# A change to a kernel

A Trainium2 kernel in raw Bass. Each change is traced through the code before it is run; then its result is given, and at the end why.

## The inputs

From the reference program:

~~~python
kernel_name = 'mk_xattn_ffn_d2_seqx_r8_369f1e'
~~~

The reference program's inputs, by name, type and shape:

~~~text
x: float32 [32, 64, 128]
ctx_1024: float32 [32, 64, 128]
mask_Bx1x1xS2_ff0: float32 [32, 1, 1, 64]
L0_xattn_w_q: float32 [128, 128]
L0_xattn_b_q: float32 [128]
L0_xattn_w_k: float32 [128, 128]
L0_xattn_b_k: float32 [128]
L0_xattn_w_v: float32 [128, 128]
L0_xattn_b_v: float32 [128]
L0_xattn_w_o: float32 [128, 128]
L0_xattn_b_o: float32 [128]
L0_ffn_shared_gate: float32 [128, 352]
L0_ffn_shared_up: float32 [128, 352]
L0_ffn_shared_down: float32 [352, 128]
L0_ffn_routed_gate: float32 [7, 128, 352]
L0_ffn_routed_up: float32 [7, 128, 352]
L0_ffn_routed_down: float32 [7, 352, 128]
L0_ffn_Wr: float32 [128, 7]
L0_ffn_routing_bias: float32 [7]
L1_xattn_tgt_bias: float32 [1, 1, 64, 64]
L1_xattn_src_wq: float32 [128, 128]
L1_xattn_src_bq: float32 [128]
L1_xattn_src_wk: float32 [128, 128]
L1_xattn_src_bk: float32 [128]
L1_xattn_src_wv: float32 [128, 128]
L1_xattn_src_bv: float32 [128]
L1_xattn_src_wo: float32 [128, 128]
L1_xattn_src_bo: float32 [128]
L1_xattn_tgt_wq: float32 [128, 128]
L1_xattn_tgt_bq: float32 [128]
L1_xattn_tgt_wk: float32 [128, 128]
L1_xattn_tgt_bk: float32 [128]
L1_xattn_tgt_wv: float32 [128, 128]
L1_xattn_tgt_bv: float32 [128]
L1_xattn_tgt_wo: float32 [128, 128]
L1_xattn_tgt_bo: float32 [128]
L1_xattn_lstm_w: float32 [384, 512]
L1_xattn_lstm_b: float32 [512]
L1_xattn_ffn_w1: float32 [128, 512]
L1_xattn_ffn_b1: float32 [512]
L1_xattn_ffn_w2: float32 [512, 128]
L1_xattn_ffn_b2: float32 [128]
L1_ffn_wg: float32 [128, 8]
L1_ffn_w1: float32 [8, 128, 512]
L1_ffn_b1: float32 [8, 512]
L1_ffn_w2: float32 [8, 512, 128]
L1_ffn_b2: float32 [8, 128]
~~~

## The kernel

This version passes the check below. Parts that the changes do not touch are left out, as marked.

~~~python
from contextlib import ExitStack
import concourse.bass as bass
import numpy as np
from concourse import mybir
F32 = mybir.dt.float32
U32 = mybir.dt.uint32
I32 = mybir.dt.int32
F32R = mybir.dt.float32r
ALU = mybir.AluOpType
ACT = mybir.ActivationFunctionType
AX = mybir.AxisListType
P = 128
D = 128
B, S = 32, 64
T = B * S
NT = T // P
H, DK = 16, 8
RG = 4
HR = H // RG
NC = H // 2
# ... lines 21 to 28 left out
NF = DFF // P
# ... lines 30 to 37 left out
GRP = T // 512
# ... lines 39 to 43 left out
NU0, NU1 = NT, 2 * NT
# ... lines 45 to 50 left out
C_BQ, C_BK, C_BV = [0, 3, 6], [1, 4, 7], [2, 5, 8]
C_BO1, C_BO2 = 9, 10
C_LB, C_F1, C_B1 = 11, 15, 19
N_COLS = C_B1 + E1 * NF
def wait(eng, sem, value):
    if isinstance(value, int) and value <= 0:
        return
    eng.wait_ge(sem, value)
# ... lines 59 to 81 left out
def known(v, *values):
    return isinstance(v, int) and v in values
def build(nc, io, out):
    with ExitStack() as ctx:
# ... lines 86 to 93 left out
        X = sb("X", [P, NT, D])
        xnT = sb("xnT", [P, T])
# ... lines 96 to 108 left out
        xn = [big[:, 5120 + i * 512:5632 + i * 512].rearrange("p (t d) -> p t d", t=4) for i in range(2)]
# ... lines 110 to 115 left out
        kvs = [sb(f"kvs{i}", [P, P]) for i in range(2)]
        qT = [sb(f"qT{i}", [P, P]) for i in range(2)]
# ... lines 118 to 125 left out
        xo = [sb(f"xo{i}", [P, D]) for i in range(2)]
        wat = sb("wat", [P, 12, D])
# ... lines 128 to 130 left out
        lw = sb("lw", [P, 3, 4 * P])
# ... lines 132 to 135 left out
        cols = sb("cols", [P, N_COLS])
        rows = sb("rows", [P, 2, D])
# ... lines 138 to 147 left out
        before = small[:, 0:NR * NR]
# ... lines 149 to 166 left out
        lwo = [sb(f"lwo{u}", [P, 4 * P]) for u in range(2)]
# ... lines 168 to 175 left out
        earlier = sb("earlier", [P, P])
# ... lines 177 to 184 left out
        both = spent[:, 20 * P:20 * P + 2 * NT].rearrange("p (i u) -> p i u", u=2)
# ... lines 186 to 190 left out
        w2s = sb("w2s", [P, E1, NF, D])
        hE = [sb("hE0", [P, NF, CAP]), sb("hE1", [P, NF, 64 + CAP])]
        xn_last = hE[1][:, :, :].rearrange("p c t -> p (c t)")[:, 0:512].rearrange("p (t d) -> p t d", t=4)
        SC = psum("SC", [P, RG, 512])
        PJ = psum("PJ", [P, 512])
        PT = psum("PT", [P, 2, 512])
        MI = psum("MI", [P, 512])
        TPB = [MI, PJ]
        def y_bank(e, j):
            return SC[:, j, 0:P] if e == E1 - 1 else TPB[e % 2][:, j * P:j * P + P]
        names = """x_loaded consts_loaded expert_w_loaded attn_w_loaded moe0_w_loaded late_w_loaded lstm_w_loaded b2r_loaded warm_ready
# ... lines 202 to 208 stand in the diff
            gate_done gu_done silu_done h_done down_done acc_done
            gates_done o_gate_done first_tanh tanh_done o_done ab_done c_done tc_done h_ready
            f_done relu_done f2_done f_added rows_transposed rows_evacuated last_evacuated rows_logits rows_copied lead_ready
            gate_step gexp_ready onehot_ready hot_turned hot_copied sums_done sums_copied count_done block_ready token_kept both_ready lane_ready both_summed home_ready gate_kept rows_stored pool_newton
            xin_transposed xin_copied e1_done e1_relu_a e1_relu_v e2_done y_biased y_ready
            out_stored""".split()
        s = {n: sem(n) for n in names}
        kv_loaded = [sem(f"kv_loaded{i}") for i in range(2)]
        xin_loaded = [sem(f"xin_loaded{i}") for i in range(E1)]
        y_written = sem("y_written")
        N_CONST, N_ATTN, N_MOE, N_LATE, N_LSTM = 10, 1, 5, 6, 2
        block = ctx.enter_context(nc.Block())
        @block.sync
        def _(sp):
            sp.dma_start(X[:, :, :], io["x"].rearrange("(i p) d -> p i d", p=P)).then_inc(s["x_loaded"], 16)
            for dst, src in ((ident, "ident"), (cols, "cols"), (hm, "hm"), (small, "small"), (rows, "rows"),
                             (rb, "rb"), (sooner, "sooner"), (wr, "wr"), (wg1, "wg1"), (token, "token")):
                sp.dma_start(dst[:].rearrange("p a b -> p (a b)") if len(dst.shape) == 3 else dst[:, :],
                             io[src]).then_inc(s["consts_loaded"], 16)
            sp.dma_start(wat[:, :, :], io["wat"]).then_inc(s["attn_w_loaded"], 16)
            def ctx_tile(i, p):
                sp.dma_start(kvs[p][:, :], io["ctxT"][:, bass.ds(i * P, P)]).then_inc(kv_loaded[p], 16)
            def load0(n, p):
# ... lines 232 to 248 stand in the diff
                             (tb[0:64, :], io["tb"]), (tb[64:128, :], io["tb"]), (same_b[:, :], io["same_b"])):
                sp.dma_start(dst, src).then_inc(s["late_w_loaded"], 16)
            def ctx_again(i):
                wait(sp, s["proj_done"], NU0 + 2 * i - 1)
                ctx_tile(i, 0)
            def expert_weights(e):
                sp.dma_start(w1s[:, bass.ds(e, 1), :].rearrange("p a f -> p (a f)"),
                             io["e1w1"][bass.ds(e * P, P), :]).then_inc(s["expert_w_loaded"], 16)
                sp.dma_start(w2s[:, bass.ds(e, 1), :, :].rearrange("p a c d -> p (a c) d"),
                             io["e1w2"][bass.ds(e * DFF, DFF), :].rearrange("(c p) d -> p c d", p=P)
# ... lines 259 to 261 left out
            for dst, src in ((b2r[:, :, :], "b2r"), (earlier[:, :], "earlier"), (sums, "sums"), (base, "base"),
                             (limit, "limit"),
                             (lanes, "lanes"), (blocks, "blocks")):
                sp.dma_start(dst, io[src]).then_inc(s["b2r_loaded"], 16)
# ... lines 266 to 268 left out
            sp.dma_start(x_mid.rearrange("(i p) d -> p i d", p=P), X[:, :, :]).then_inc(s["x_mid_stored"], 16)
# ... lines 270 to 273 left out
            sp.wait_ge(s["ln_xn"], 3 * GRP)
            x_steps = x_mid.rearrange("(b i l) d -> l b i d", b=B, l=4)
            for l in range(4):
                sp.dma_start(X[32 * l:32 * l + 32, :, :], x_steps[l]).then_inc(s["x_mid_loaded"], 16)
# ... lines 278 to 283 left out
            for a, (lo, hi) in enumerate(GROUPS):
# ... lines 285 to 288 left out
                sp.wait_ge(s["ln_xn"], 3 * GRP + a + 1)
# ... lines 290 to 293 left out
            for l in range(4):
                sp.dma_start(out_steps[l], X[32 * l:32 * l + 32, :, :]).then_inc(s["out_stored"], 16)
# ... lines 296 to 298 left out
        def _(pool):
# ... lines 300 to 311 left out
            pool.wait_ge(s["consts_loaded"], 16 * N_CONST)
            def scaled(ap, factor):
                link(pool.tensor_scalar(ap, ap, factor, None, ALU.mult))
            for a in range(3):
                scaled(cols[:, C_BQ[a]:C_BQ[a] + 1], QSCALE)
            link(pool.tensor_tensor(cols[:, C_BO1:C_BO1 + 1], cols[:, C_BO1:C_BO1 + 1], cols[:, C_BO2:C_BO2 + 1],
                                    ALU.add))
# ... lines 319 to 333 stand in the diff
                ins.then_inc(s["pool_newton"], 1)
                pool.wait_ge(s["pool_newton"], tiny[0])
            def mean_of(a, b):
                m, n = mean[:, a:b], nw[:, a:b]
                nlink(pool.tensor_tensor(m, st[:, a:b, 1], st[:, a:b, 4], ALU.add))
                nlink(pool.tensor_scalar(m, m, 0.5, None, ALU.mult))
                nlink(pool.tensor_tensor(n, st[:, a:b, 1], st[:, a:b, 4], ALU.subtract))
                nlink(pool.tensor_tensor(n, n, n, ALU.mult))
                nlink(pool.tensor_scalar(n, n, 0.25, None, ALU.mult))
            def variance_of(a, b):
                v, n, r = var[:, a:b], nw[:, a:b], rstd[:, a:b]
                nlink(pool.tensor_tensor(v, st[:, a:b, 2], st[:, a:b, 5], ALU.add))
                nlink(pool.tensor_scalar(v, v, 1.0 / D, EPS, ALU.mult, ALU.add))
                nlink(pool.tensor_tensor(v, v, n, ALU.add))
                nlink(pool.tensor_scalar(r.bitcast(I32), v.bitcast(I32), -0.5, float(0x5F3759DF), ALU.mult, ALU.add))
            def refine_of(a, b):
                v, n, r = var[:, a:b], nw[:, a:b], rstd[:, a:b]
                nlink(pool.tensor_tensor(n, r, r, ALU.mult))
                nlink(pool.tensor_tensor(n, n, v, ALU.mult))
                nlink(pool.tensor_scalar(n, n, -0.5, 1.5, ALU.mult, ALU.add))
                nlink(pool.tensor_tensor(r, n, r, ALU.mult))
            def rows_of(dst, a, lo, hi):
                for t in range(lo, hi):
                    i = a + t
                    last = pool.tensor_scalar(dst[:, t, :], X[:, i, :], mean[:, i:i + 1], rstd[:, i:i + 1],
# ... lines 359 to 364 stand in the diff
                    mean_of(0, 4)
                elif n == 6:
                    variance_of(0, 4)
                    refine_of(0, 4)
                elif n == 7:
                    refine_of(0, 4)
                    refine_of(0, 4)
                elif n == 8:
                    rows_of(xn[0], 0, 0, 2)
                elif n == 9:
                    rows_of(xn[0], 0, 2, 4)
            def resid2(e):
                for u, (w, parts) in enumerate(((wg, wgP), (wu, wuP))):
                    resid(2 * e + u, u)
                    src, hi, lo = w[:, bass.ds(e, 1), :].rearrange("p a k -> p (a k)"), *(
                        part[:, bass.ds(e * HID, HID)] for part in parts)
                    pool.tensor_copy(hi, src).then_inc(s["w_rounded"], 1)
                    pool.wait_ge(s["w_rounded"], 2 * e + u + 1)
                    pool.tensor_tensor(lo, src, hi, ALU.subtract).then_inc(s["w_split"], 1)
                    first_rows(2 * e + u)
            pool.sem_inc(s["resid_done"], 2)
            for e in range(NU0 // 2):
                resid2(e)
            for q in range(1, GRP):
                pool.wait_ge(s["ln_evacuated"], GRP + q + 1)
                pool.tensor_tensor(*(a[:, q * 512:q * 512 + 512] for a in (xP[1], xnT, xP[0])), ALU.subtract
                                   ).then_inc(s["x_split"], 1)
            pool.wait_ge(s["late_w_loaded"], 16 * N_LATE)
            pool.wait_ge(s["fold_done"], 2)
            pool.wait_ge(s["lstm_w_loaded"], 16 * N_LSTM)
# ... lines 395 to 398 left out
            pool.sem_inc(s["prep_done"], 1)
            pool.wait_ge(s["ln_evacuated"], 2 * GRP + 1)
            def kv_copy(i):
                pool.wait_ge(s["proj_done"], NU0 + 2 * i)
                pool.tensor_copy(kvs[1][:, :], xnT[:, bass.ds(i * P, P)]).then_inc(s["kv_copied"], 1)
            def mask_copy(i, p):
                wait(pool, s["scores_done"], NU0 + 2 * i - 3 if not known(i, 0, 1) else 0)
                pool.tensor_copy(mrow[p][:, :], msk[:, bass.ds(i, 1), :].rearrange("p a s -> p (a s)")
                                 ).then_inc(s["mask_ready"], 1)
            def tile(i, p):
                if known(i, NT - 5):
                    pool.wait_ge(s["ln_evacuated"], 3 * GRP)
# ... lines 411 to 413 left out
                pool.tensor_copy(xtm.rearrange("p (t b) -> p b t", b=B)[:, bass.ds(2 * i, 2), :],
                                 xnT[:, bass.ds(i * P, P)].rearrange("p (b t) -> p b t", b=2)).then_inc(s["xtm_copied"], 1)
# ... lines 416 to 419 left out
            pool.wait_ge(s["ln_stats"], 3 * NT)
# ... lines 421 to 435 left out
            pool.tensor_copy(both[:, :, 0:1], token[:, :].unsqueeze(2)).then_inc(s["token_kept"], 1)
            pool.wait_ge(s["token_kept"], 1)
            pool.wait_ge(s["block_ready"], 1)
            pool.tensor_tensor(both_at, in_block.unsqueeze(3).broadcast_to([P, NT, NQ, 2]),
                               both.unsqueeze(2).broadcast_to([P, NT, NQ, 2]), ALU.mult).then_inc(s["both_ready"], 1)
            pool.wait_ge(s["rows_stored"], 2 * 64 * len(GROUPS))
            pool.wait_ge(s["home_ready"], 1)
            def gathers(e):
                for q, r, _, _ in parts_of(e):
                    if r == 0:
                        pool.indirect_dma_start(xin[q], None, rows_in,
                                                bass.IndirectOffsetOnAxis(ap=home[:, q:q + 1], axis=0),
                                                bounds_check=T - 1, oob_is_err=False).then_inc(xin_loaded[e], 16)
            def scatters(e):
                for j, (q, _, _, w) in enumerate(parts_of(e)):
                    if e % 2 == 1 or w == P:
                        pool.wait_ge(s["y_ready"], 3 * e + j + 1)
                        pool.indirect_dma_start(out, bass.IndirectOffsetOnAxis(ap=home[:, q:q + 1], axis=0),
                                                xin[q][:, D:2 * D], None, bounds_check=T - 1, oob_is_err=False
# ... lines 455 to 460 left out
                    gathers(e + AHEAD)
                scatters(e)
        @block.tensor
        def _(pe):
            def keep_warm(bank, n):
                for _ in range(n):
# ... lines 467 to 477 stand in the diff
            def route_logits(g):
                pe.wait_ge(s["ln_evacuated"], GRP + g + 1)
                for t in range(4):
                    o, i = 32 * g + 8 * t, 4 * g + t
                    last = pe.matmul(PJ[:, o:o + 8], xnT[:, i * P:i * P + P], wr[:, :], start=True, stop=True)
                last.then_inc(s["logits_done"], 1)
            def proj(a, n, i, p):
                if a == 0 or a == 1:
                    cnt = (NU0 // 2 + i + 1) if a == 1 else None
                    if a == 1:
                        pe.wait_ge(kv_loaded[0], 16 * cnt)
                    elif isinstance(n, int):
                        pe.wait_ge(kv_loaded[p], 16 * (n // 2 + 1))
                    else:
                        pe.wait_ge(kv_loaded[p], 8 * (n - p) + 16)
                else:
                    pe.wait_ge(s["kv_copied"], i + 1)
                wait(pe, s["kexp_ready"], n)
                xt = xnT[:, bass.ds(i * P, P)]
                pe.matmul(PJ[:, 0:P], wat[:, 4 * a + 1, :], xt, start=True, stop=True)
                pe.matmul(PJ[:, P:2 * P], wat[:, 4 * a + 2, :], kvs[p][:, :], start=True, stop=True)
                pe.matmul(PJ[:, 2 * P:3 * P], kvs[p][:, :], wat[:, 4 * a + 3, :], start=True, stop=True
                          ).then_inc(s["proj_done"], 1)
            def scores(n, p, read_sem, read_count, masked=None, tile=None):
                pe.wait_ge(s["q_ready"], n + 1)
                pe.wait_ge(s["kexp_ready"], n + 1)
                wait(pe, s[read_sem], read_count)
                if masked is not None:
                    pe.wait_ge(s["mask_ready"], tile + 1)
                    for r in range(RG):
                        for b in range(2):
                            pe.matmul(SC[S * b:S * b + S, r, 0:HR * S], sel[32 * r:32 * r + 2, S * b:S * b + S],
                                      mrow[masked][32 * r:32 * r + 2, :].unsqueeze(1).broadcast_to([2, HR, S]),
                                      start=True, stop=False)
                for r in range(RG):
                    for b in range(2):
                        last = pe.matmul(SC[S * b:S * b + S, r, 0:HR * S], qT[p][32 * r:32 * r + 32, S * b:S * b + S],
                                         kexp[p][32 * r:32 * r + 32, :, S * b:S * b + S], start=(masked is None), stop=True)
                last.then_inc(s["scores_done"], 1)
            def probs_t(n, p):
                wait(pe, s["pt_copied"], 2 * n)
                pe.wait_ge(s["exp_done"], n + 1)
                for h in range(2):
                    for c in range(4):
                        last = pe.transpose(PT[:, h, c * P:c * P + P], sc[p][:, 8 * h + 2 * c:8 * h + 2 * c + 2, :],
                                            ident[:, :])
                    last.then_inc(s["pt_done"], 1)
            def pv(n, p, v):
                pe.wait_ge(s["v_copied"], n + 1)
                for c in range(NC):
                    if c % 4 == 0:
                        pe.wait_ge(s["pt_copied"], 2 * n + 1 + c // 4)
                    for b in range(2):
                        last = pe.matmul(MI[S * b:S * b + S, 18 * c:18 * c + 18], PTs[p][:, c, S * b:S * b + S],
                                         vblk[v][:, c, b, :, :], start=True, stop=True)
                last.then_inc(s["pv_done"], 1)
# ... lines 534 to 547 stand in the diff
                pe.matmul(MI[:, P:2 * P], oT[p][:, :], wat[:, 0, :], start=True, stop=True).then_inc(s["wo_done"], 1)
            def step0(n, v):
                p = v % 2
                if not known(n, 0):
                    probs_t(n - 1, 1 - p)
                if not known(n, NU0 - 1):
                    scores(n + 1, 1 - p, "soft_done", n + 1)
                if not known(n, 0, 1):
                    pe.wait_ge(s["norm_done"], n - 1)
# ... lines 557 to 564 stand in the diff
                    pv(n - 1, 1 - p, (v - 1) % 4)
# ... lines 566 to 578 stand in the diff
            probs_t(NU0 - 1, 1)
            pe.wait_ge(s["norm_done"], NU0 - 1)
            out0(NU0 - 3, 1)
            out_t(NU0 - 2, 0)
            route_logits(0)
            pe.wait_ge(s["soft_done"], NU0)
            pe.wait_ge(s["moe0_w_loaded"], 16 * N_MOE)
            pe.wait_ge(s["x0_split"], 1)
            for q in range(GRP):
                wait(pe, s["x_split"], q)
# ... lines 589 to 594 left out
                def down(e):
                    pe.wait_ge(s["h_done"], q * NCH + LAST[e] + 1)
                    pe.wait_ge(s["acc_done"], q * E0 + e + 1)
                    for t in range(4):
                        for c, (_, w) in enumerate(CH):
                            h = hD[e // QUAD] if e % QUAD == QUAD - 1 and c == 2 else hT[e % 2][:, c, :]
                            last = pe.matmul(PT[:, e % 2, t * P:t * P + P], h[0:w, t * P:t * P + P],
                                             wd[0:w, e, c, :], start=(c == 0), stop=(c == 2))
                    last.then_inc(s["down_done"], 1)
                for a, (e, c) in enumerate(CHUNKS):
                    wait(pe, s["h_done"], q * NCH + a - 1)
# ... lines 606 to 611 left out
                    if q == 0 and a == 0:
                        pe.wait_ge(s["ot_copied"], NU0 - 1)
                        pe.wait_ge(s["xo_ready"], NU0 - 2)
# ... lines 615 to 623 left out
                    if q == 0 and a == 17:
                        pe.wait_ge(s["xo_ready"], NU0)
                        rows_turned(GRP + 1, MI)
                    elif q == 0 and a == 19:
                        pe.wait_ge(s["ln_evacuated"], GRP + 2)
# ... lines 629 to 632 left out
                    elif q == 0 and a == 21:
                        pe.wait_ge(s["ln_evacuated"], GRP + 3)
# ... lines 635 to 639 left out
                    elif q and a == 17:
                        pe.wait_ge(s["ln_evacuated"], 2 * GRP + q - 1)
                        rows_turned(2 * GRP + q - 1, MI)
                    elif q == GRP - 1 and a == 18:
                        pe.wait_ge(s["ln_evacuated"], 2 * GRP + 1)
# ... lines 645 to 652 left out
            def step1(m, v, i):
# ... lines 654 to 663 left out
                if known(m, BIAS_COLS):
                    pe.wait_ge(s["prep_done"], 2)
                    pe.wait_ge(s["kexp_ready"], n + 3)
# ... lines 667 to 671 left out
                if isinstance(m, int) and 0 <= m - LAST_ROWS < 4:
                    pe.wait_ge(s["kexp_ready"], n + 3)
                    pe.wait_ge(s["ln_xn"], 3 * GRP)
# ... lines 675 to 677 left out
                if known(m, LAST_ROWS + 5):
                    pe.wait_ge(s["ln_evacuated"], 3 * GRP)
# ... lines 680 to 684 left out
            pe.wait_ge(s["ln_evacuated"], 3 * GRP - 1)
# ... lines 686 to 696 left out
            pe.wait_ge(s["soft_done"], NA)
# ... lines 698 to 732 left out
            def rows_t(a, lo, hi):
                pe.wait_ge(s["ln_xn"], 3 * GRP + a + 1)
                wait(pe, s["rows_copied"], a)
# ... lines 736 to 746 left out
            def lstm_step(k, kp, j, more):
# ... lines 748 to 777 left out
                if k >= 2:
                    if j == 0:
                        wait(pe, s["f_added"], k - 2)
                    ffn_out(k - 2, j, PT[:, 0, 0:P])
                if k >= 1:
                    wait(pe, s["relu_done"], 4 * (k - 1) + j)
# ... lines 784 to 812 left out
            pe.transpose(PT[:, 0, 0:P], hot, ident[:, :]).then_inc(s["hot_turned"], 1)
# ... lines 814 to 820 left out
            pe.matmul(PJ[:, 0:P], earlier[:, :], all_in, start=False, stop=True).then_inc(s["count_done"], 1)
            def expert_in(e, p):
                pe.wait_ge(xin_loaded[e], 32 if e % 2 else 48)
                wait(pe, s["xin_copied"], e - 1)
# ... lines 825 to 827 left out
            def expert_mid(e, p, chunks):
                pe.wait_ge(s["xin_copied"], e + 1)
                for c in chunks:
                    if c % 2 == 0:
                        wait(pe, s["e1_relu_a"], 2 * e - 1 + c // 2)
                    else:
                        wait(pe, s["e1_relu_v"], 2 * e - 1 + c // 2)
                    pe.matmul(SC[:, c, 0:CAP], w1s[:, e, c * P:c * P + P], xsT[p][:, :], start=True, stop=True
                              ).then_inc(s["e1_done"], 1)
            def expert_out(e, p, j):
                pe.wait_ge(s["e1_relu_a"], 2 * e + 2)
                pe.wait_ge(s["e1_relu_v"], 2 * e + 2)
                wait(pe, s["y_ready"], 3 * e - 3)
                _, r, _, w = parts_of(e)[j]
# ... lines 842 to 855 left out
            keep_warm(SC[:, 1, :], 13)
            pe.wait_ge(s["both_ready"], 1)
            for i in range(NT):
                if i % 4 == 0:
                    pe.wait_ge(s["lane_ready"], i // 4 + 1)
                last = pe.matmul(MI[:, 0:2 * NQ], at_lane[:, i, :], both_at[:, i, :, :], start=(i == 0), stop=(i == NT - 1))
            last.then_inc(s["both_summed"], 1)
            keep_warm(SC[:, 3, :], BURST)
# ... lines 864 to 871 left out
        def _(act):
            act.wait_ge(s["warm_ready"], 1)
            act.activation(rs[0][:, 0:1], warm[:, 0:1], ACT.Exp)
            act.wait_ge(s["prep_done"], 1)
            def rows_kept(m, bank):
                q = m % GRP
                act.wait_ge(s["ln_transposed"], m + 1)
                if GRP <= m < 2 * GRP:
# ... lines 880 to 890 stand in the diff
                        last = act.activation(vblk[v][64 * h:64 * h + 64, :, b, h, 0:DK], src[:, :, h, :], ACT.Copy)
                last.then_inc(s["v_copied"], 1)
            def exp(n, p):
                act.wait_ge(s["soft_done"], n + 1)
                act.activation(sc[p][:, :, :], sc[p][:, :, :], ACT.Exp).then_inc(s["exp_done"], 1)
            def pt_copy(n, p):
                for h in range(2):
                    act.wait_ge(s["pt_done"], 2 * n + 1 + h)
                    act.activation(PTs[p][:, 4 * h:4 * h + 4, :], PT[:, h, :].rearrange("p (c t) -> p c t", c=4),
                                   ACT.Copy).then_inc(s["pt_copied"], 1)
            def ot_copy(a, n, p):
                act.wait_ge(s["ot_done"], n + 1)
                act.activation(oT[p][:, :], MI[:, 0:P], ACT.Identity, bias=cols[:, C_BV[a]:C_BV[a] + 1]
                               ).then_inc(s["ot_copied"], 1)
            def otm_copy(n, u, i):
                act.wait_ge(s["ot_done"], n + 1)
# ... lines 907 to 914 stand in the diff
                act.activation(xo[p][:, :], MI[:, P:2 * P], ACT.Copy).then_inc(s["xo_ready"], 1)
            def step0(n, v):
                p = v % 2
# ... lines 918 to 923 stand in the diff
                    ot_copy(0, n - 2, p)
# ... lines 925 to 939 stand in the diff
            pt_copy(NU0 - 1, 1)
            ot_copy(0, NU0 - 2, 0)
            xo_copy(NU0 - 3, 1)
            def route_exp(a, b, count):
                act.wait_ge(s["route_step"], count)
                act.activation(r1[:, a:b, 0:NR], r1[:, a:b, 0:NR], ACT.Exp, scale=-1.0).then_inc(s["sig_ready"], 1)
            route_exp(0, 4, 2)
            for q in range(GRP):
                for a in range(NCH):
# ... lines 949 to 955 left out
                    elif q == 0 and a in (18, 20):
                        rows_kept(GRP + (a - 16) // 2, MI)
                    elif q == 1 and a == 0:
                        rows_kept(GRP + 3, MI)
                    elif q == 1 and a == 5:
                        route_exp(4, NT, ROUTE_STEPS + 2)
                    elif q and a == 18:
                        rows_kept(2 * GRP + q - 1, MI)
# ... lines 964 to 966 left out
            def step1(m, v, i):
                n, p = NU0 + m, v % 2
                if isinstance(m, int) and 0 <= m - LAST_ROWS - 1 < 4:
                    o = (11 + m - LAST_ROWS) * P
                    act.wait_ge(s["proj_done"], n + 3)
                    last = act.activation(xnT[:, o:o + P], PJ[:, 384:512], ACT.Copy)
                    if m == LAST_ROWS + 4:
                        last.then_inc(s["ln_evacuated"], 1)
# ... lines 975 to 986 left out
            def g_copy(k, kp, g, bank):
                act.wait_ge(s["g_done"], BLK * k + g + 1)
                act.activation(G[kp][:, :, g, :], bank[:, 0:P].rearrange("p (t b) -> p t b", t=BLK), ACT.Identity,
                               bias=l_bias[:, g:g + 1]).then_inc(s["g_copied"], 1)
# ... lines 991 to 994 left out
            def lstm_pair(g, more):
                for kp in range(2):
                    for j in range(BLK):
# ... lines 998 to 1004 left out
                        else:
# ... lines 1006 to 1009 left out
                            act.activation(th[u][:, 3, :], [MI, PJ][u][:, 0:B], ACT.Tanh).then_inc(s["o_done"], 1)
# ... lines 1011 to 1013 left out
                        act.activation(tc[u][:, :], c2[u][:, :], ACT.Tanh, scale=0.5).then_inc(s["tc_done"], 1)
# ... lines 1015 to 1028 left out
            act.activation(xnT[:, 11 * P:15 * P], PT[:, 1, :], ACT.Copy).then_inc(s["rows_evacuated"], 1)
            act.wait_ge(s["hot_turned"], 1)
            act.activation(r4[:, :, :].rearrange("p i e -> p (i e)"), PT[:, 0, 0:P], ACT.Copy).then_inc(s["hot_copied"], 1)
            act.wait_ge(s["gate_step"], 6)
            act.activation(r1[:, :, :], r1[:, :, :], ACT.Exp).then_inc(s["gexp_ready"], 1)
            def xin_copy(e, p):
                act.wait_ge(s["xin_transposed"], e + 1)
                act.activation(xsT[p][:, :], PT[:, p, 0:CAP], ACT.Copy).then_inc(s["xin_copied"], 1)
            def relus(e, p):
                wait(act, s["e2_done"], 3 * e - 3)
                for c in (0, 2):
                    act.wait_ge(s["e1_done"], NF * e + c + 1)
                    act.activation(hE[p][:, c, 64 * p:64 * p + CAP], SC[:, c, 0:CAP], ACT.Relu,
                                   bias=cols[:, bass.ds(C_B1 + NF * e + c, 1)]).then_inc(s["e1_relu_a"], 1)
# ... lines 1043 to 1048 left out
        def _(dve):
            dve.wait_ge(s["x_loaded"], 16)
            newton = [0]
            def link(ins):
                newton[0] += 1
                ins.then_inc(s["ln_newton"], 1)
                dve.wait_ge(s["ln_newton"], newton[0])
# ... lines 1056 to 1060 left out
            def variance(a, b):
                link(dve.tensor_tensor(var[:, a:b], st[:, a:b, 2], st[:, a:b, 5], ALU.add))
                link(dve.scalar_tensor_tensor(var[:, a:b], var[:, a:b], 1.0 / D, nw[:, a:b], ALU.mult, ALU.add))
                link(dve.tensor_scalar(var[:, a:b], var[:, a:b], EPS, None, ALU.add))
            def first_guess(a, b):
                link(dve.tensor_scalar(guess[:, a:b], var[:, a:b].bitcast(I32), 1, None, ALU.logical_shift_right))
                link(dve.tensor_scalar(rstd[:, a:b].bitcast(I32), guess[:, a:b], -1.0, float(0x5F3759DF), ALU.mult,
                                       ALU.add))
            def refine(a, b):
                link(dve.scalar_tensor_tensor(nw[:, a:b], rstd[:, a:b], -0.5, rstd[:, a:b], ALU.mult, ALU.mult))
                link(dve.tensor_tensor(nw[:, a:b], nw[:, a:b], var[:, a:b], ALU.mult))
                link(dve.scalar_tensor_tensor(rstd[:, a:b], nw[:, a:b], 1.5, rstd[:, a:b], ALU.add, ALU.mult))
            def rsqrt(a, b):
                moments(a, b)
                variance(a, b)
                first_guess(a, b)
                for _ in range(3):
                    refine(a, b)
            def stats(a, b):
                for i in range(a, b):
                    dve.bn_stats(st[:, i, :], X[:, i, :]).then_inc(s["ln_stats"], 1)
            def normalise(m):
                wait(dve, s["ln_transposed"], m - 1)
                for t in range(4):
                    i = 4 * (m % GRP) + t
                    last = dve.tensor_scalar(xn[m % 2][:, t, :], X[:, i, :], mean[:, i:i + 1], rstd[:, i:i + 1],
# ... lines 1087 to 1096 stand in the diff
            def soft(a, n, p, i):
                dve.wait_ge(s["scores_done"], n + 1)
                ps = SC[:, :, 0:HR * S].rearrange("p r (j k) -> p r j k", j=HR)
                t = sc[p][:, :, :]
                t4 = t.rearrange("p (r j) k -> p r j k", r=RG)
                if a < 2:
                    dve.tensor_reduce(mx[p][:, :].rearrange("p (r j) -> p r j", r=RG), ps, AX.X, ALU.max
                                      ).then_inc(s["max_done"], 1)
                    wait(dve, s["pt_done"], 2 * (n - 1))
                    dve.wait_ge(s["max_done"], n + 1)
                    dve.tensor_tensor(t4, ps, mx[p][:, :].rearrange("p (r j) -> p r j", r=RG).unsqueeze(3).broadcast_to(
                        [P, RG, HR, S]), ALU.subtract).then_inc(s["soft_done"], 1)
                else:
                    wait(dve, s["pt_done"], 2 * (n - 1))
                    dve.tensor_tensor(t4, ps, tb[:, :].unsqueeze(1).broadcast_to([P, H, S]).rearrange("p (r j) k -> p r j k", r=RG), ALU.add
                                      ).then_inc(s["biased_done"], 1)
                    dve.wait_ge(s["biased_done"], i + 1)
                    dve.tensor_reduce(mx[p][:, :], t, AX.X, ALU.max).then_inc(s["max_done"], 1)
                    dve.wait_ge(s["max_done"], n + 1)
                    dve.tensor_tensor(t, t, mx[p][:, :].unsqueeze(2).broadcast_to([P, H, S]), ALU.subtract
                                      ).then_inc(s["soft_done"], 1)
            def norm(n, p):
                dve.wait_ge(s["pv_done"], n + 1)
                o = MI[:, 0:18 * NC].rearrange("p (h d) -> p h d", h=H)
                dve.reciprocal(rs[p][:, :].unsqueeze(2), o[:, :, DK:DK + 1]).then_inc(s["recip_done"], 1)
                dve.wait_ge(s["recip_done"], n + 1)
# ... lines 1123 to 1136 stand in the diff
                if not known(n, 0, 1):
                    norm(n - 2, p)
                if n < NU0 - 2:
                    front(0, n + 2, p)
                if n == 7:
                    dve.wait_ge(s["resid_done"], 2 + 4)
                    stats(0, 4)
# ... lines 1144 to 1146 left out
            dve.wait_ge(s["ln_evacuated"], GRP + 1)
            dve.tensor_tensor(*(a[:, 0:512] for a in (xP[1], xnT, xP[0])), ALU.subtract).then_inc(s["x0_split"], 1)
# ... lines 1149 to 1153 left out
            def route(a, b, count, part):
                pr = r2[:, a:b, 0:NR]
                flat = rbf[:, a:b, :, :].rearrange("p i e j -> p i (e j)")
                if part == 0:
                    dve.wait_ge(s["logits_done"], b // 4)
                    dve.tensor_copy(lg[:, a:b, :], PJ[:, 8 * a:8 * b].rearrange("p (i e) -> p i e", e=8)
# ... lines 1160 to 1184 left out
            def root_of(a, b, at):
                if at == 10:
                    dve.wait_ge(s["ln_stats"], NT + b if a == 4 and b == NT else 2 * NT + b)
# ... lines 1188 to 1194 left out
            def between(q, a):
                if q == 0:
# ... lines 1197 to 1200 left out
                    if a in (6, 8, 9):
                        i = {6: 4, 8: 8, 9: 12}[a]
                        dve.wait_ge(s["resid_done"], 2 + i + 4)
# ... lines 1204 to 1221 left out
            for q in range(GRP):
                def acc(e):
# ... lines 1224 to 1226 left out
                    if e == 0:
                        x4 = X[:, 4 * q:4 * q + 4, :].rearrange("p a d -> p (a d)")
                        dve.tensor_tensor(x4, PT[:, e % 2, :], x4, ALU.add).then_inc(s["acc_done"], 1)
                        return
                    for t in range(4):
                        xt = X[:, 4 * q + t, :]
# ... lines 1233 to 1261 left out
            def step1(m, v, i):
# ... lines 1263 to 1267 left out
                if known(m, BIAS_COLS + 1):
                    dve.wait_ge(s["v_copied"], n + 3)
# ... lines 1270 to 1276 left out
            def add_tile(i, bank):
                dve.wait_ge(s["f2_done"], i + 1)
                xt = X[:, i, :]
                dve.tensor_tensor(xt, bank, xt, ALU.add).then_inc(s["f_added"], 1)
            def tile_stats(i):
                dve.wait_ge(s["f_added"], i + 1)
                dve.bn_stats(st[:, i, :], X[:, i, :]).then_inc(s["ln_stats"], 1)
# ... lines 1284 to 1286 left out
            def copy_logits(a):
                lo, hi = GROUPS[a]
                src = PT[:, 1, :] if a < 3 else SC[:, 0, :]
# ... lines 1290 to 1292 left out
            def of_group(a, lo, hi, r):
                if r == 2:
                    dve.wait_ge(s["ln_stats"], 3 * NT + hi)
# ... lines 1296 to 1304 left out
                elif r == 10:
                    for i in range(lo + 2, hi):
                        last = row(i)
                    last.then_inc(s["ln_xn"], 1)
                elif r == 11:
                    dve.wait_ge(s["rows_transposed"], a + 1)
                    dve.tensor_copy(xnT[:, lo * P:hi * P], PT[:, 1, 0:(hi - lo) * P]).then_inc(s["rows_evacuated"], 1)
                elif r == 14:
                    copy_logits(a)
            def first_copy(g):
                dve.wait_ge(s["first_tanh"], g + 1)
                dve.tensor_scalar(G[0][:, :, g, :], SC[:, g, 0:P].rearrange("p (t b) -> p t b", t=BLK), l_bias[:, g:g + 1],
                                  None, ALU.add).then_inc(s["g_copied"], 1)
            dve.wait_ge(s["x_mid_loaded"], 64)
            for t in range(S):
# ... lines 1320 to 1338 left out
                dve.scalar_tensor_tensor(Hall[:, t, :], th[u][:, 3, :], 1.0,
                                         tc[u][:, :], ALU.add, ALU.mult).then_inc(s["h_ready"], 1)
                if t < NT // 2:
                    x2 = X[:, 2 * t:2 * t + 2, :]
                    dve.tensor_tensor(x2, x2, rows[:, 1:2, :].broadcast_to([P, 2, D]), ALU.add).then_inc(s["b2_added"], 1)
# ... lines 1344 to 1357 left out
            dve.wait_ge(s["ln_stats"], 4 * NT)
# ... lines 1359 to 1361 left out
            last.then_inc(s["ln_xn"], 1)
            dve.wait_ge(s["rows_transposed"], 4)
            dve.tensor_copy(xnT[:, 15 * P:NT * P], PJ[:, 0:P]).then_inc(s["last_evacuated"], 1)
# ... lines 1365 to 1383 left out
            dve.tensor_copy(sums_in, MI[:, 0:2 * P]).then_inc(s["sums_copied"], 1)
# ... lines 1385 to 1396 left out
            dve.tensor_tensor(in_block, v2[:, :].unsqueeze(2).broadcast_to([P, NT, NQ]),
                              blocks.unsqueeze(1).broadcast_to([P, NT, NQ]), ALU.is_equal).then_inc(s["block_ready"], 1)
# ... lines 1399 to 1405 left out
            dve.tensor_scalar(home[:, :].unsqueeze(2), summed[:, :, 0:1], NO_TOKEN, None, ALU.add).then_inc(s["home_ready"], 1)
            dve.tensor_copy(gate[:, :].unsqueeze(2), summed[:, :, 1:2]).then_inc(s["gate_kept"], 1)
            def relu(e, p, c):
                wait(dve, s["e2_done"], 3 * e - 3)
# ... lines 1410 to 1419 left out
            def finished(e):
                dve.wait_ge(s["y_biased"], 3 * e + 3)
                for j, (q, r, _, w) in enumerate(parts_of(e)):
                    y = xin[q][r:r + w, D:2 * D]
                    dve.wait_ge(s["e2_done"], 3 * e + (j + 1 if e == E1 - 1 else 3))
                    dve.scalar_tensor_tensor(y, y_bank(e, j)[r:r + w, :], gate[r:r + w, q:q + 1], y,
                                             ALU.mult, ALU.add).then_inc(s["y_ready"], 1)
# ... lines 1427 to 1451 left out
    for first in range(0, E0, QUAD):
# ... lines 1453 to 1515 left out
~~~

## The check

Each version is built for the chip and then run in the instruction-level simulator with its race detector on. The run must end, and the outputs must be finite and agree with the reference within bounds. A version can fail by a data race, a semaphore race, a deadlock, NaN or inf, wrong values, a read of memory that it has not written, or a refusal by the build. The simulator fills memory that was never written with NaN and refuses most reads of bytes that still belong to an earlier tile.

## Change 1, to the kernel above

~~~diff
--- before.py
+++ after.py
@@ -202,7 +202,7 @@
             prep_done prep_step
             ln_stats ln_newton ln_xn ln_transposed ln_evacuated logits_done logits_copied
             x0_split x_split w_rounded w_split
-            proj_done q_ready kexp_ready scores_done biased_done max_done soft_done exp_done
+            proj_done second_k q_ready kexp_ready scores_done biased_done max_done soft_done exp_done
             mask_ready pt_done pt_copied pv_done recip_done norm_done ot_done ot_copied wo_done xo_ready resid_done
             v_copied fold_done fold_copied l_bias_ready kv_copied g_done g_copied xtm_copied bo_added b2_added x_mid_stored x_mid_loaded
             route_step sig_ready route_done
@@ -232,17 +232,21 @@
                 wait(sp, s["proj_done"], n - 1)
                 ctx_tile(n, p)
             load0(0, 0)
+            load0(1, 1)
             sp.dma_start(lw[:, :, :], io["lw"]).then_inc(s["lstm_w_loaded"], 16)
-            load0(1, 1)
+            load0(2, 0)
             sp.dma_start(f1[:, :], io["f1"]).then_inc(s["lstm_w_loaded"], 16)
+            load0(3, 1)
             sp.dma_start(wg[:, :, :], io["wg"]).then_inc(s["moe0_w_loaded"], 16)
+            load0(4, 0)
             sp.dma_start(wu[:, :, :], io["wu"]).then_inc(s["moe0_w_loaded"], 16)
+            load0(5, 1)
             for c in range(2):
                 sp.dma_start(wd[:, :, c, :], io["wd"][:, c * P:c * P + P, :].rearrange("e p d -> p e d")
                              ).then_inc(s["moe0_w_loaded"], 16)
             sp.dma_start(wd[0:96, :, 2, :], io["wd"][:, 256:352, :].rearrange("e p d -> p e d")
                          ).then_inc(s["moe0_w_loaded"], 16)
-            for n in range(2, NU0):
+            for n in range(6, NU0):
                 load0(n, n % 2)
             for dst, src in ((f2[:, :, :], io["f2"].rearrange("(c p) d -> p c d", p=P)),
                              (msk[:, :, :], io["msk"]), (sel[:, :], io["sel"]),
@@ -319,15 +323,6 @@
             scaled(cols[:, C_LB:C_LB + 1], 0.5)
             scaled(cols[:, C_LB + 2:C_LB + 4], 0.5)
             pool.sem_inc(s["prep_done"], 1)
-            pool.wait_ge(s["ln_xn"], GRP)
-            pool.tensor_tensor(X[:, :, :], X[:, :, :], rows[:, 0:1, :].broadcast_to([P, NT, D]), ALU.add
-                               ).then_inc(s["bo_added"], 1)
-            pool.wait_ge(s["bo_added"], 1)
-            pool.wait_ge(s["moe0_w_loaded"], 16 * N_MOE)
-            def resid(n, p):
-                pool.wait_ge(s["xo_ready"], n + 1)
-                xt = X[:, bass.ds(n, 1), :].rearrange("p a d -> p (a d)")
-                pool.tensor_tensor(xt, xo[p][:, :], xt, ALU.add).then_inc(s["resid_done"], 1)
             tiny = [0]
             def nlink(ins):
                 tiny[0] += 1
@@ -359,6 +354,27 @@
                                               ALU.subtract, ALU.mult)
                 if hi == 4:
                     last.then_inc(s["ln_xn"], 1)
+            def rsqrt_of(a, b):
+                pool.wait_ge(s["ln_stats"], b)
+                mean_of(a, b)
+                variance_of(a, b)
+                for _ in range(3):
+                    refine_of(a, b)
+            rsqrt_of(4, 8)
+            rows_of(xn[1], 4, 0, 4)
+            rsqrt_of(8, NT)
+            for m in (2, 3):
+                pool.wait_ge(s["ln_transposed"], m - 1)
+                rows_of(xn[m % 2], 4 * m, 0, 4)
+            pool.wait_ge(s["ln_xn"], GRP)
+            pool.tensor_tensor(X[:, :, :], X[:, :, :], rows[:, 0:1, :].broadcast_to([P, NT, D]), ALU.add
+                               ).then_inc(s["bo_added"], 1)
+            pool.wait_ge(s["bo_added"], 1)
+            pool.wait_ge(s["moe0_w_loaded"], 16 * N_MOE)
+            def resid(n, p):
+                pool.wait_ge(s["xo_ready"], n + 1)
+                xt = X[:, bass.ds(n, 1), :].rearrange("p a d -> p (a d)")
+                pool.tensor_tensor(xt, xo[p][:, :], xt, ALU.add).then_inc(s["resid_done"], 1)
             def first_rows(n):
                 if n == 5:
                     pool.wait_ge(s["ln_stats"], NT + 4)
@@ -467,11 +483,13 @@
                     pe.matmul(bank, warm[:, 0:P], warm[:, :], start=True, stop=True)
             pe.wait_ge(s["warm_ready"], 1)
             keep_warm(SC[:, 0, :], 18)
-            pe.wait_ge(s["ln_newton"], 8)
-            keep_warm(SC[:, 0, :], 8)
+            pe.wait_ge(s["ln_newton"], 6)
+            keep_warm(SC[:, 0, :], 7)
             pe.wait_ge(s["consts_loaded"], 16 * N_CONST)
             def rows_turned(m, bank):
                 pe.wait_ge(s["ln_xn"], m + 1)
+                if m < GRP:
+                    wait(pe, s["ln_evacuated"], m)
                 for t in range(4):
                     last = pe.transpose(bank[:, t * P:t * P + P], xn[m % 2][:, t, :], ident[:, :])
                 last.then_inc(s["ln_transposed"], 1)
@@ -534,14 +552,13 @@
             def out_t(n, p):
                 pe.wait_ge(s["norm_done"], n + 1)
                 pe.transpose(MI[:, 0:P], on[p][:, :, :], ident[:, :]).then_inc(s["ot_done"], 1)
-            for q in range(GRP):
-                wait(pe, s["ln_evacuated"], q - 1)
-                rows_turned(q, TPB[q % 2])
-                if q:
-                    keep_warm(SC[:, 1, :], 2)
+            pe.wait_ge(s["prep_done"], 1)
             pe.wait_ge(s["attn_w_loaded"], 16 * N_ATTN)
-            pe.wait_ge(s["prep_done"], 1)
-            pe.wait_ge(s["ln_evacuated"], GRP)
+            def first_fold(u):
+                pe.wait_ge(s["kexp_ready"], u + 1)
+                pe.wait_ge(s["lstm_w_loaded"], 16 * N_LSTM)
+                pe.matmul(PT[:, u, :], wat[:, 4 + 4 * u, :], lw[:, 1, :], start=True, stop=True
+                          ).then_inc(s["fold_done"], 1)
             def out0(n, p):
                 pe.wait_ge(s["ot_copied"], n + 1)
                 wait(pe, s["xo_ready"], n)
@@ -557,8 +574,12 @@
                     if not known(n, 2):
                         out0(n - 3, 1 - p)
                     out_t(n - 2, p)
+                if known(n, 0, 1):
+                    rows_turned(n + 2, MI)
                 if not known(n, NU0 - 3, NU0 - 2, NU0 - 1):
                     proj(0, n + 3, n + 3, 1 - p)
+                if known(n, 1):
+                    pe.wait_ge(s["ln_evacuated"], GRP)
                 if not known(n, 0):
                     wait(pe, s["ot_copied"], n - 1)
                     wait(pe, s["xo_ready"], n - 2)
@@ -566,13 +587,26 @@
                 if known(n, NU0 - 2):
                     pe.wait_ge(s["kexp_ready"], NU0)
                     rows_turned(GRP, PJ)
-            proj(0, 0, 0, 0)
-            pe.wait_ge(s["lstm_w_loaded"], 16 * N_LSTM)
-            pe.matmul(PT[:, 0, :], wat[:, 4, :], lw[:, 1, :], start=True, stop=True).then_inc(s["fold_done"], 1)
+            pe.wait_ge(kv_loaded[0], 16)
+            pe.matmul(PT[:, 0, 0:P], wat[:, 2, :], kvs[0][:, :], start=True, stop=True)
+            pe.matmul(PJ[:, 2 * P:3 * P], kvs[0][:, :], wat[:, 3, :], start=True, stop=True
+                      ).then_inc(s["proj_done"], 1)
+            rows_turned(0, MI)
+            pe.wait_ge(kv_loaded[1], 16)
+            pe.matmul(PT[:, 1, 0:P], wat[:, 2, :], kvs[1][:, :], start=True, stop=True).then_inc(s["second_k"], 1)
+            pe.wait_ge(s["v_copied"], 1)
+            pe.wait_ge(s["ln_evacuated"], 1)
+            for n in range(2):
+                pe.matmul(PJ[:, n * P:n * P + P], wat[:, 1, :], xnT[:, n * P:n * P + P], start=True, stop=True)
+            pe.matmul(PJ[:, 2 * P:3 * P], kvs[1][:, :], wat[:, 3, :], start=True, stop=True
+                      ).then_inc(s["proj_done"], 1)
             scores(0, 0, "soft_done", 0)
-            proj(0, 1, 1, 1)
-            pe.matmul(PT[:, 1, :], wat[:, 8, :], lw[:, 1, :], start=True, stop=True).then_inc(s["fold_done"], 1)
+            pe.wait_ge(s["q_ready"], 2)
+            pe.wait_ge(s["v_copied"], 2)
             proj(0, 2, 2, 0)
+            first_fold(0)
+            first_fold(1)
+            rows_turned(1, MI)
             pe.wait_ge(s["fold_copied"], 2)
             for n in range(NU0):
                 step0(n, n % 4)
@@ -880,11 +914,14 @@
                     act.activation(xP[0][:, q * 512:q * 512 + 512], bank[:, :], ACT.Copy)
                 act.activation(xnT[:, q * 512:q * 512 + 512], bank[:, :], ACT.Copy).then_inc(s["ln_evacuated"], 1)
             def q_copy(a, n, p):
-                act.wait_ge(s["proj_done"], n + 1)
-                act.activation(qT[p][:, :], PJ[:, 0:P], ACT.Identity, bias=cols[:, C_BQ[a]:C_BQ[a] + 1],
+                first = known(n, 0, 1)
+                act.wait_ge(s["proj_done"], 2 if first else n + 1)
+                act.activation(qT[p][:, :], PJ[:, n * P:n * P + P] if first else PJ[:, 0:P], ACT.Identity, bias=cols[:, C_BQ[a]:C_BQ[a] + 1],
                                scale=QSCALE).then_inc(s["q_ready"], 1)
             def v_copy(n, v):
                 wait(act, s["pv_done"], n - 3)
+                if known(n, 0):
+                    act.wait_ge(s["proj_done"], 1)
                 for b in range(2):
                     src = PJ[64 * b:64 * b + 64, 2 * P:3 * P].rearrange("p (c h d) -> p c h d", c=NC, h=2)
                     for h in range(2):
@@ -907,8 +944,6 @@
                 act.activation(otm[u].rearrange("p (t b) -> p b t", b=B)[:, bass.ds(2 * i, 2), :],
                                MI[:, 0:P].rearrange("p (b t) -> p b t", b=2), ACT.Identity,
                                bias=cols[:, C_BV[1 + u]:C_BV[1 + u] + 1]).then_inc(s["ot_copied"], 1)
-            for q in range(GRP):
-                rows_kept(q, TPB[q % 2])
             def xo_copy(n, p):
                 act.wait_ge(s["wo_done"], n + 1)
                 act.wait_ge(s["resid_done"], n + 1)
@@ -918,6 +953,10 @@
                 if not known(n, NU0 - 2, NU0 - 1):
                     q_copy(0, n + 2, p)
                     v_copy(n + 2, (v + 2) % 4)
+                if known(n, 0):
+                    for u in range(2):
+                        fold_copy(u)
+                    rows_kept(1, MI)
                 if not known(n, 0):
                     pt_copy(n - 1, 1 - p)
                 if not known(n, 0, 1):
@@ -925,15 +964,20 @@
                 if not known(n, 0, 1, 2):
                     xo_copy(n - 3, 1 - p)
                 exp(n, p)
+                if known(n, 0, 1):
+                    rows_kept(n + 2, MI)
                 if n == NU0 - 1:
                     rows_kept(GRP, PJ)
-            for n in range(2):
-                q_copy(0, n, n)
-                v_copy(n, n)
-                act.wait_ge(s["fold_done"], n + 1)
-                act.activation(lwo[n][:, 0:P], PT[:, n, 0:P], ACT.Copy, scale=0.5)
-                act.activation(lwo[n][:, P:2 * P], PT[:, n, P:2 * P], ACT.Copy)
-                act.activation(lwo[n][:, 2 * P:4 * P], PT[:, n, 2 * P:4 * P], ACT.Copy, scale=0.5
+            v_copy(0, 0)
+            rows_kept(0, MI)
+            q_copy(0, 0, 0)
+            q_copy(0, 1, 1)
+            v_copy(1, 1)
+            def fold_copy(u):
+                act.wait_ge(s["fold_done"], u + 1)
+                act.activation(lwo[u][:, 0:P], PT[:, u, 0:P], ACT.Copy, scale=0.5)
+                act.activation(lwo[u][:, P:2 * P], PT[:, u, P:2 * P], ACT.Copy)
+                act.activation(lwo[u][:, 2 * P:4 * P], PT[:, u, 2 * P:4 * P], ACT.Copy, scale=0.5
                                ).then_inc(s["fold_copied"], 1)
             for n in range(NU0):
                 step0(n, n % 4)
@@ -1087,10 +1131,15 @@
                                              ALU.subtract, ALU.mult)
                 last.then_inc(s["ln_xn"], 1)
             def front(a, n, p):
-                dve.wait_ge(s["q_ready"], n + 1)
-                dve.wait_ge(s["v_copied"], n + 1)
+                if known(n, 0, 1):
+                    dve.wait_ge(s["second_k" if n else "proj_done"], 1)
+                    k_bank = PT[:, n, 0:P]
+                else:
+                    dve.wait_ge(s["q_ready"], n + 1)
+                    dve.wait_ge(s["v_copied"], n + 1)
+                    k_bank = PJ[:, P:2 * P]
                 wait(dve, s["scores_done"], n - 1)
-                k_in = PJ[:, P:2 * P].unsqueeze(1).broadcast_to([P, HR, P])
+                k_in = k_bank.unsqueeze(1).broadcast_to([P, HR, P])
                 alone = hm[:, :].unsqueeze(2).broadcast_to([P, HR, P])
                 dve.scalar_tensor_tensor(kexp[p][:, :, :], k_in, cols[:, C_BK[a]:C_BK[a] + 1], alone, ALU.add, ALU.mult
                 ).then_inc(s["kexp_ready"], 1)
@@ -1123,14 +1172,16 @@
                 wait(dve, s["ot_done"], n - 1)
                 dve.tensor_tensor(on[p][:, :, :], o[:, :, 0:DK], rs[p][:, :].unsqueeze(2).broadcast_to([P, H, DK]),
                                   ALU.mult).then_inc(s["norm_done"], 1)
-            stats(0, NT)
-            dve.wait_ge(s["ln_stats"], NT)
-            rsqrt(0, NT)
-            for q in range(GRP):
-                normalise(q)
+            stats(0, 4)
+            dve.wait_ge(s["ln_stats"], 4)
+            rsqrt(0, 4)
+            normalise(0)
+            stats(4, 8)
             dve.wait_ge(s["prep_done"], 1)
             front(0, 0, 0)
+            stats(8, 12)
             front(0, 1, 1)
+            stats(12, NT)
             def step0(n, v):
                 p = v % 2
                 soft(0, n, p, None)
~~~

### Trace

1. The hunks, in the diff's order.
   - Names: adds semaphore `second_k`.
   - SP: `load0(1..5)` is interleaved with the lw, f1, wg, wu and wd loads, and the loop starts at 6.
   - Pool: `rsqrt_of` and rows for groups 1 to 3 are inserted (st, mean, nw, var, rstd, xn, `ln_xn`). The bias add and `resid` move after them.
   - PE warm-up: `ln_newton` threshold 8 becomes 6, and the repeat count 8 becomes 7. `rows_turned` waits on `ln_evacuated` for m < GRP.
   - PE start: the four-group transpose loop goes and `first_fold` comes. `step0` turns rows 2 and 3 in MI. The first two projections are split over PT and PJ.
   - ACT: `q_copy` reads PJ at n*P for n = 0, 1. `v_copy(0)` has its own wait. `rows_kept` and `fold_copy` move.
   - DVE: `front` reads K from PT for n = 0, 1. Stats are split and only group 0 is normalised.

2. SP queue: can a load wait on work that needs a later load? `load0(n)` waits `proj_done >= n-1`. Load 2 needs 1, which needs only kvs[0] and wat, both issued before. Load 3 needs 2 (kvs[1], xnT group 0). Load 4 needs 3, from `proj(0, 2, 2, 0)`, with kv_loaded[0] at 32 from load 2. Load 5 needs 4, from PE `step0(0)`, behind `first_fold`, whose `lstm_w_loaded` 32 comes from lw and f1, both issued before load 3. None needs wg, wu or wd. Reuse: kvs[0] is last read by the V0 matmul, which gives 1; kvs[1] by the V1 matmul, which gives 2, with K1 issued before it. The Trainium skill says matmuls complete in program order. The queue drains.

3. `ln_xn`: can Pool's increment satisfy the wait meant for DVE's? DVE runs `stats(0, 4)`, `rsqrt(0, 4)`, `normalise(0)` (increment 1), then `stats(4, 8)`. Pool starts with `pool.wait_ge(s["ln_stats"], b)`, b = 8. The eighth bn_stats is behind `normalise(0)` on DVE's queue, which is strict FIFO by the Trainium skill, so 1 comes first. Pool adds 2, 3 and 4, since each `rows_of(..., 0, 4)` ends with hi == 4. The later n == 8 call has hi = 2 and adds none; n == 9 gives 5, as before. Counts agree.

4. Statistics data. DVE touches mean, var, nw and rstd at 0:4; Pool touches 4:8, then 8:16. `rsqrt_of(8, NT)` waits `ln_stats` 16, reached after `front(0, 1, 1)` and `stats(12, NT)`. Each Pool step is chained by `nlink`, so `rows_of` reads finished mean and rstd. Three refinements match the other path. X is read by Pool after DVE, which itself waited `x_loaded`, released it. The in-place bias add comes after `ln_stats` 16 and `ln_xn` 4, hence after every DVE read of X by stats and normalise.

5. xn slots. m=0 goes in xn[0] (DVE), m=1 in xn[1] (Pool). m=2 into xn[0] waits `ln_transposed >= 1`; m=3 into xn[1] waits 2. PE increments after group 0 and group 1, which read exactly those slots. Aliases of `big` are in lines left out; the printed first_rows code writes xn[0] during attention as well, but xn[1] in that period is not settled by a printed line.

6. MI during start-up. `rows_turned(0, MI)` is first. ACT copies it and gives `ln_evacuated` 1. `rows_turned(1, MI)` waits 1, `rows_turned(2, MI)` in `step0(0)` waits 2, `rows_turned(3, MI)` in `step0(1)` waits 3. Then `if known(n, 1): pe.wait_ge(s["ln_evacuated"], GRP)` stands before `pv(0, ...)` writes MI. No bank access overlaps.

7. PJ during start-up. V0 goes to PJ columns 256:384, `proj_done` 1; ACT `v_copy(0)` waits 1. Before Q0, Q1 and V1 enter that bank, PE waits `v_copied` 1. `proj_done` 2 then releases `q_copy(0)`, `q_copy(1)` (columns 0:128 and 128:256) and `v_copy(1)`. Does `proj(0, 2, ...)` overwrite them early? `pe.wait_ge(s["q_ready"], 2)` and `pe.wait_ge(s["v_copied"], 2)` close it. For projection 3, `kexp_ready` 3 comes from `front(0, 2)`, which waits `q_ready` 3 and `v_copied` 3, so all readers of bank PJ are done.

8. PT. K0 goes to bank 0 and K1 to bank 1. `front(0, 0)` waits `proj_done` 1, after K0 in PE order; `front(0, 1)` waits `second_k` 1. `first_fold(u)` overwrites bank u only after `kexp_ready >= u+1`, when DVE has read it. ACT copies on `fold_done`; `fold_copied` 2 is waited before `step0(0)`, and `probs_t(0)` writes PT only in `step0(1)`. Weight slices match `proj`: wat 1 for Q, 2 for K, 3 for V, and wat 4 and 8 for the folds.

9. xnT availability. Q0 and Q1 read columns 0:256 after `ln_evacuated` 1, and projections 2 and 3 are also group 0. Projection 4 runs in `step0(1)`; PE passed 2 in `step0(0)` and 3 in `rows_turned(3, MI)`. Projection 8 runs in `step0(5)`, after the wait for 4. Every tile is present.

10. Is there a cycle between engines? PE waits `fold_copied` 2. ACT gets there through `v_copy(0)`, `rows_kept(0)`, the q and v copies, and `step0(0)` with `proj_done` 3, all of it issued by PE beforehand. ACT then blocks on `rows_kept(1)`, whose transposes precede PE's fold wait. Those need `ln_xn` 2, from Pool after `ln_stats` 8. In `step0(0)`, PE's `scores(1)` needs `soft_done` 1 (DVE) and `rows_turned(2)` needs `ln_xn` 3, which needs `ln_stats` 16; DVE gets past `front(0, 1)` on `second_k`, issued early. ACT's `exp(0)` needs only `soft_done` 1, then it takes group 2. In `step0(1)`, ACT's `pt_copy(0)` follows PE's `probs_t(0)`, first in that step; `exp(1)` needs DVE `soft(1)`; then it takes group 3. PE waits for 4 only after turning group 3 and issuing projection 4, whose `kexp_ready` 4 comes from DVE `step0(1)`, fed by ACT `q_copy(3)` and `v_copy(3)`. No cycle.

11. Remaining places. `moe0_w_loaded` 80 gates Pool's residual work; wd is behind load 5 (`proj_done` 4), and ACT first needs `resid_done` at `xo_copy(0)` in `step0(3)`. Python names: `fold_copy` is defined before the ACT loop calls `step0`; `resid` is defined before `resid2` is called; `first_fold` stands before use. `ln_newton` 6 is there for the warm-up, and DVE's count of links does not depend on the slice. Operands: Pool's new work is on SBUF only, ACT and DVE read fp32 PSUM.

12. Weighing. Nothing followed leads to a failure. The riskiest new access is projection 2's overwrite of PJ while ACT still reads Q1 and V1; the explicit `q_ready` 2 and `v_copied` 2 waits close it. The residual doubt is the unprinted layout around xn[1]. The forecast is a pass.

Verdict before the run: it passes the check (chance of passing: 85 in 100).

### Result

The version passed the check. It also gave the right result on a Trainium2 chip.

## Why change 1 passed

A near version failed with a data race:

~~~text
PsumBankConflict: PSUM bank conflict (core 0): DVE READ(PT) and the earlier Activation READ(PT) both use PSUM bank 5, partitions 0-31, and nothing orders them: the earlier instruction is Activation instruction #3 and engine DVE is only synchronized with Activation instructions through #0.
Prior Instruction I-5740 : ACT Activation out=[dt.float32@vblk0_set+18441:[[288, 64], [36, 8], [1, 8]]] in=[dt.float32@PT_set+136:[[1024, 64], [16, 8], [1, 8]], 0, 1, 0] func=ActivationFunctionType.Copy 
[cut]
~~~

From that version to this one (the hunks that bear on the fault; one other is left out):

~~~diff
--- before.py
+++ after.py
@@ -555,12 +555,6 @@
             pe.wait_ge(s["prep_done"], 1)
             pe.wait_ge(s["attn_w_loaded"], 16 * N_ATTN)
-            def first_kv(n):
-                pe.wait_ge(kv_loaded[n], 16)
-                pe.matmul(PT[:, n, 0:P], wat[:, 2, :], kvs[n][:, :], start=True, stop=True)
-                pe.matmul(PT[:, n, P:2 * P], kvs[n][:, :], wat[:, 3, :], start=True, stop=True
-                          ).then_inc(s["proj_done"], 1)
             def first_fold(u):
                 pe.wait_ge(s["kexp_ready"], u + 1)
-                pe.wait_ge(s["v_copied"], u + 1)
                 pe.wait_ge(s["lstm_w_loaded"], 16 * N_LSTM)
                 pe.matmul(PT[:, u, :], wat[:, 4 + 4 * u, :], lw[:, 1, :], start=True, stop=True
@@ -594,13 +588,20 @@
                     pe.wait_ge(s["kexp_ready"], NU0)
                     rows_turned(GRP, PJ)
-            first_kv(0)
+            pe.wait_ge(kv_loaded[0], 16)
+            pe.matmul(PT[:, 0, 0:P], wat[:, 2, :], kvs[0][:, :], start=True, stop=True)
+            pe.matmul(PJ[:, 2 * P:3 * P], kvs[0][:, :], wat[:, 3, :], start=True, stop=True
+                      ).then_inc(s["proj_done"], 1)
             rows_turned(0, MI)
-            first_kv(1)
+            pe.wait_ge(kv_loaded[1], 16)
+            pe.matmul(PT[:, 1, 0:P], wat[:, 2, :], kvs[1][:, :], start=True, stop=True).then_inc(s["second_k"], 1)
+            pe.wait_ge(s["v_copied"], 1)
             pe.wait_ge(s["ln_evacuated"], 1)
             for n in range(2):
-                pe.matmul(PJ[:, n * P:n * P + P], wat[:, 1, :], xnT[:, n * P:n * P + P], start=True, stop=True
-                          ).then_inc(s["q_done"], 1)
+                pe.matmul(PJ[:, n * P:n * P + P], wat[:, 1, :], xnT[:, n * P:n * P + P], start=True, stop=True)
+            pe.matmul(PJ[:, 2 * P:3 * P], kvs[1][:, :], wat[:, 3, :], start=True, stop=True
+                      ).then_inc(s["proj_done"], 1)
             scores(0, 0, "soft_done", 0)
             pe.wait_ge(s["q_ready"], 2)
+            pe.wait_ge(s["v_copied"], 2)
             proj(0, 2, 2, 0)
             first_fold(0)
@@ -915,14 +916,13 @@
             def q_copy(a, n, p):
                 first = known(n, 0, 1)
-                act.wait_ge(s["q_done" if first else "proj_done"], n + 1)
+                act.wait_ge(s["proj_done"], 2 if first else n + 1)
                 act.activation(qT[p][:, :], PJ[:, n * P:n * P + P] if first else PJ[:, 0:P], ACT.Identity, bias=cols[:, C_BQ[a]:C_BQ[a] + 1],
                                scale=QSCALE).then_inc(s["q_ready"], 1)
             def v_copy(n, v):
                 wait(act, s["pv_done"], n - 3)
-                first = known(n, 0, 1)
-                if first:
-                    act.wait_ge(s["proj_done"], n + 1)
+                if known(n, 0):
+                    act.wait_ge(s["proj_done"], 1)
                 for b in range(2):
-                    src = (PT[64 * b:64 * b + 64, n, P:2 * P] if first else PJ[64 * b:64 * b + 64, 2 * P:3 * P]).rearrange("p (c h d) -> p c h d", c=NC, h=2)
+                    src = PJ[64 * b:64 * b + 64, 2 * P:3 * P].rearrange("p (c h d) -> p c h d", c=NC, h=2)
                     for h in range(2):
                         last = act.activation(vblk[v][64 * h:64 * h + 64, :, b, h, 0:DK], src[:, :, h, :], ACT.Copy)
@@ -1133,5 +1133,5 @@
             def front(a, n, p):
                 if known(n, 0, 1):
-                    dve.wait_ge(s["proj_done"], n + 1)
+                    dve.wait_ge(s["second_k" if n else "proj_done"], 1)
                     k_bank = PT[:, n, 0:P]
                 else:
~~~

The easiest place to break is the first K and V hand-over. DVE `front(0, n, n)` and ACT `v_copy(n, n)` run at once, and nothing orders them. The rule comes from the message and the Trainium skill's PSUM page alike: two engines may not use one bank and quadrant unordered, two reads included.

In the near version `first_kv` put K in `PT[:, n, 0:P]` and V in `PT[:, n, P:2 * P]`, one bank. Both readers were released by `proj_done` n + 1. The message shows an ACT Copy at `PT_set+136`, column 136 of the first PT bank, so it is the V0 copy. The DVE instruction is not named in what is printed; it is likely `front(0, 0, 0)`.

This version writes V with `pe.matmul(PJ[:, 2 * P:3 * P], kvs[0][:, :], wat[:, 3, :]`, while K stays in PT. ACT reads PJ and DVE reads PT. Later users of each bank are ordered: `first_fold` waits `kexp_ready` u + 1 before it overwrites K. PE waits `v_copied` 1 before Q0, Q1 and V1 enter PJ, then `q_ready` 2 and `v_copied` 2 before projection 2. From projection 2 on, K and V share PJ again, and `front` waits for both `q_ready` and `v_copied`.

The trace in hindsight. The forecast was right. Steps 7 and 8 decided it: they place V in PJ and K in PT and order each bank's reuse. Neither sets ACT's V read against DVE's K read, which is the hazard the near version met, and step 12 names a different access as riskiest.

Step 2 is false in "which needs only kvs[0] and wat": PE also passes `warm_ready` 1, `ln_newton` 6, `consts_loaded` 16 * 10 = 160 and `prep_done` 1 first. None of these needs load 2, so the queue still drains.

Step 5 left the alias of xn[1] open because lines are left out. The pass met no race there.

To carry over. When the wait that kept two engines' reads of a PSUM tile apart is dropped to start earlier, check which bank each operand lies in. ScalarE and VectorE reads of disjoint columns in one bank and quadrant still collide.
